# A change to a kernel

A Trainium2 kernel in Tile for eight cores. Each change is traced through the code before it is run; then its result is given, and at the end why.

## The inputs

From the reference program:

~~~python
kernel_name = 'mk_macaron_d1_jaxref_r4_f051a0'
~~~

The reference program's inputs, by name, type and shape, before any split over the cores:

~~~text
L0_attn_x: bfloat16 [1, 2048, 512]
L0_attn_wq: bfloat16 [512, 512]
L0_attn_wk: bfloat16 [512, 128]
L0_attn_wv: bfloat16 [512, 128]
L0_attn_wo: bfloat16 [512, 512]
L0_ffn_router_w: bfloat16 [8, 512]
L0_ffn_w1: bfloat16 [8, 512, 256]
L0_ffn_w2: bfloat16 [8, 512, 256]
L0_ffn_w3: bfloat16 [8, 256, 512]
~~~

## The kernel

This version passes the check below.

~~~python
import math
import ml_dtypes
import numpy as np
from concourse import bass, mybir
F = mybir.dt.float32
B = mybir.dt.bfloat16
AF = mybir.ActivationFunctionType
AL = mybir.AluOpType
ENG = mybir.EngineType
T, D, QH, KVH, HD, G = 2048, 512, 16, 4, 32, 4
NE, DFF = 8, 256
NC_ = 8
TOK = T // NC_
P = 128
GROUPS = [list(range(8))]
EPS = 1e-5
def input_shard_spec():
    return {}
def _tables():
    freqs = 1.0 / 10000.0 ** (np.arange(0, HD, 2, dtype=np.float32) / HD)
    t = np.arange(T, dtype=np.float32)
    ang = t[:, None] * freqs[None, :]
    cos = np.tile(np.cos(ang), (1, 2))
    sin = np.tile(np.sin(ang), (1, 2))
    cs = np.zeros((NC_, P, 2 * TOK + 16), np.float32)
    for c in range(NC_):
        tok = 8 * np.arange(TOK) + c
        cs[c, :, :TOK] = np.tile(cos[tok].T, (4, 1))
        cs[c, :, TOK:2 * TOK] = np.tile(sin[tok].T, (4, 1))
        p = np.arange(P)
        tk = 8 * (p % 16) + p // 16
        tq = 8 * np.arange(16) + c
        cs[c, :, 2 * TOK:] = (tk[:, None] <= tq[None, :])
    rot = np.zeros((P, 2 * P), np.float32)
    rot[:, :P] = np.eye(P)
    for g in range(4):
        for d in range(16):
            rot[g * 32 + d + 16, P + g * 32 + d] = -1.0
            rot[g * 32 + d, P + g * 32 + d + 16] = 1.0
    bf = ml_dtypes.bfloat16
    return cs.astype(bf), rot.astype(bf)
def kernel(tc, ins, outs):
    nc = tc.nc
    out = outs[0]
    x = ins["L0_attn_x"]
    cs_np, rot_np = _tables()
    cs_d = nc.inline_tensor(cs_np, name="rope_mask_tables")
    rot_d = nc.inline_tensor(rot_np, name="rot_ident")
    pid = nc.sync.partition_id()
    from contextlib import ExitStack
    with ExitStack() as es:
        cst = es.enter_context(tc.sbuf_pool(name="cst", bufs=1))
        wk_ = es.enter_context(tc.sbuf_pool(name="wrk", bufs=2))
        ps = es.enter_context(tc.psum_pool(name="ps", bufs=1))
        es1 = ExitStack()
        ps1 = es1.enter_context(tc.psum_pool(name="ps1", bufs=1))
        xr = x[0].rearrange("(j r) d -> r j d", r=NC_)
        xin = [cst.tile([P, D], B, name=f"xin{t}") for t in range(2)]
        w1 = [cst.tile([P, 4, DFF], B, name=f"w1_{e}") for e in range(NE)]
        w2 = [cst.tile([P, 4, DFF], B, name=f"w2_{e}") for e in range(NE)]
        w3 = [cst.tile([P, 2, D], B, name=f"w3_{e}") for e in range(NE)]
        src = [(w1, "L0_ffn_w1"), (w2, "L0_ffn_w2"), (w3, "L0_ffn_w3")]
        def load_w(eng, i, e):
            tl, nm = src[i]
            eng.dma_start(out=tl[e][:], in_=ins[nm][e].rearrange("(k p) f -> p k f", p=P))
        ri = cst.tile([P, 2 * P], B, name="ri")
        rw = cst.tile([NE, D], B, name="rw")
        load_w(nc.scalar, 0, 0)
        nc.scalar.dma_start(out=ri[:], in_=rot_d[:, :])
        nc.scalar.dma_start(out=rw[:], in_=ins["L0_ffn_router_w"][:, :])
        for t in range(2):
            nc.sync.dma_start(out=xin[t][:], in_=xr[bass.ds(pid, 1), t * P:(t + 1) * P, :].rearrange("o p d -> (o p) d"))
        load_w(nc.sync, 1, 0)
        load_w(nc.sync, 2, 0)
        for e in range(1, NE):
            for i in range(3):
                load_w(nc.sync, i, e)
        wk = cst.tile([P, 4, P], B, name="wk")
        nc.sync.dma_start(out=wk[:], in_=ins["L0_attn_wk"].rearrange("(p k) f -> p k f", p=P))
        wv = cst.tile([P, 4, P], B, name="wv")
        nc.sync.dma_start(out=wv[:], in_=ins["L0_attn_wv"].rearrange("(p k) f -> p k f", p=P))
        cs = cst.tile([P, 2 * TOK + 16], B, name="cs")
        nc.sync.dma_start(out=cs[:], in_=cs_d[bass.ds(pid, 1), :, :].rearrange("o p d -> (o p) d"))
        wq = cst.tile([P, 4, D], B, name="wq")
        nc.sync.dma_start(out=wq[:], in_=ins["L0_attn_wq"].rearrange("(p k) f -> p k f", p=P))
        wo = cst.tile([P, 4, D], B, name="wo")
        nc.sync.dma_start(out=wo[:], in_=ins["L0_attn_wo"].rearrange("(k p) f -> p k f", p=P))
        es.enter_context(tc.manual_schedule(engines={ENG.PE, ENG.Activation, ENG.DVE, ENG.Pool}))
        ident = ri[:, 0:P]
        rotm = ri[:, P:2 * P]
        mtile = lambda name, shape=(P, 512), dt=F: ps.tile(list(shape), dt, name=name, tag="m", bufs=2)
        nhalf = cst.tile([P, 1], F, name="nhalf")
        nc.gpsimd.memset(nhalf[:], -0.5)
        t8 = []
        for t in range(2):
            q_ = cst.tile([P, 8], F, name=f"t8_{t}")
            nc.vector.memset(q_[:], 3.0e38)
            t8.append(q_)
        warm = cst.tile([P, D], B, name="warm")
        nc.vector.memset(warm[:], 0.0)
        wps = mtile("wps")
        for i in range(11):
            nc.tensor.matmul(wps[:], warm[:, 0:P], warm[:], start=True, stop=True)
        KT = [cst.tile([P, 8, NC_, 16], B, name=f"KT{t}") for t in range(2)]
        VA = [cst.tile([P, 8, KVH * (HD + 1)], B, name=f"VA{t}") for t in range(2)]
        ev = [cst.tile([P, NC_, D], B, name=f"ev{t}") for t in range(2)]
        cc = es.enter_context(tc.collective(
            replica_groups=GROUPS, shared_outs=[a[:] for a in KT + VA + ev], sems=4))
        scopy, vcopy = nc.scalar.copy, nc.vector.tensor_copy
        def ln_stats(src):
            st = wk_.tile([P, 6], F, name="st", tag="st")
            mv = wk_.tile([P, 2], F, name="mv", tag="mv")
            ve = wk_.tile([P, 1], F, name="ve", tag="ve")
            rs = wk_.tile([P, 1], F, name="rs", tag="rs")
            nc.vector.bn_stats(st[:], src)
            nc.vector.bn_aggr(mv[:], st[:])
            nc.vector.tensor_scalar_add(ve[:], mv[:, 1:2], EPS)
            nc.gpsimd.tensor_tensor(rs[:], ve[:], nhalf[:], op=AL.pow)
            return src, mv, rs
        def ln_norm(st):
            src, mv, rs = st
            xn = wk_.tile([P, D], B, name="xn", tag="xn")
            nc.vector.tensor_scalar(xn[:], src, mv[:, 0:1], rs[:], op0=AL.subtract, op1=AL.mult)
            return xn
        def transpose_to(dst, xn, eng, strided=False):
            tp = mtile("tp", (P, 4, P), B)
            for k in range(4):
                nc.tensor.transpose(tp[:, k, :], xn[:, k::4] if strided else xn[:, k * P:(k + 1) * P], ident)
            eng(dst, tp[:])
        def router_logits(t, xnT):
            lg = mtile("lg", (P, NE))
            for k in range(4):
                nc.tensor.matmul(lg[:], xnT[:, k, :], rwT[:, k, :], start=(k == 0), stop=(k == 3))
            l = wk_.tile([P, NE], F, name="l", tag="l")
            nc.vector.tensor_copy(l[:], lg[:])
            return l
        def router_weights(t, l):
            m8 = wk_.tile([P, 8], F, name="m8", tag="m8")
            nc.vector.max(m8[:], l[:])
            mid = wk_.tile([P, 1], F, name="mid", tag="mid")
            nc.vector.tensor_scalar(mid[:], m8[:, 0:1], m8[:, 1:2], -0.5, op0=AL.add, op1=AL.mult)
            th = wk_.tile([P, NE], F, name="th", tag="th")
            nc.scalar.activation(th[:], l[:], AF.Tanh, bias=mid[:], scale=1.0)
            nc.vector.tensor_copy(t8[t][:, 0:2], m8[:, 0:2])
            r = wk_.tile([P, NE], F, name="r", tag="r")
            nc.vector.match_replace(r[:], t8[t][:], l[:], -3.0e38)
            sel = wk_.tile([P, NE], F, name="sel", tag="sel")
            nc.vector.tensor_tensor(sel[:], r[:], l[:], op=AL.not_equal)
            c0 = wk_.tile([P, NE], F, name="c0", tag="c0")
            nc.vector.scalar_tensor_tensor(c0[:], th[:], 1.0, sel[:], op0=AL.add, op1=AL.mult)
            c = wk_.tile([P, NE], B, name="c", tag="c")
            nc.vector.tensor_scalar(c[:], c0[:], 0.25, None, op0=AL.mult)
            return c
        def router_bcast(c, cb, eng):
            for h in range(2):
                cp = mtile("cp", (P, 4, P))
                for e in range(4):
                    nc.tensor.matmul(cp[:, e, :], c[:, 4 * h + e:4 * h + e + 1].to_broadcast([P, P]), ident, start=True, stop=True)
                eng(cb[:, 4 * h:4 * h + 4, :], cp[:])
        done = {}
        class Expert:
            def __init__(self, e, xnT, cb, pool, tag, bufs):
                n = self.n = P
                self.e, self.xnT, self.cb = e, xnT, cb
                self.gv = pool.tile([P, 2, 2, n], F, name="gv", tag=tag, bufs=bufs)
            def mms(self, i, w):
                for f in range(2):
                    for k in range(4):
                        nc.tensor.matmul(self.gv[:, i, f, :], w[:, k, f * P:(f + 1) * P], self.xnT[:, k, :], start=(k == 0), stop=(k == 3))
            def mm(self, i):
                self.mms(i, (w1, w2)[i][self.e])
                return self
            def project(self):
                return self.mm(0).mm(1).silu()
            def silu(self):
                n = self.n
                th = wk_.tile([P, 2, n], F, name="fth", tag=f"fth{n}", bufs=3)
                nc.scalar.activation(th[:], self.gv[:, 0], AF.Tanh, scale=0.5)
                self.u = wk_.tile([P, 2, n], B, name="fu", tag=f"fu{n}", bufs=4)
                nc.vector.scalar_tensor_tensor(self.u[:], th[:], 1.0, self.gv[:, 0], op0=AL.add, op1=AL.mult)
                return self
            def combine(self):
                n = self.n
                uc = wk_.tile([P, 2, n], B, name="fuc", tag=f"fuc{n}", bufs=3)
                nc.vector.tensor_mul(uc[:], self.u[:], self.cb.unsqueeze(1).to_broadcast([P, 2, n]))
                self.h = wk_.tile([P, 2, n], B, name="fh", tag=f"fh{n}", bufs=12)
                nc.vector.scalar_tensor_tensor(self.h[:], uc[:], 0.5, self.gv[:, 1], op0=AL.mult, op1=AL.mult)
                return self
            def all(self):
                return self.project().combine()
            def down(self, acc, o=0):
                e, i = self.e, done.setdefault(id(acc), [0, acc])
                for f in range(2):
                    nc.tensor.matmul(acc[:], self.h[:, f, o:o + P], w3[e][:, f, :], start=(i[0] == 0 and f == 0), stop=(i[0] == NE - 1 and f == 1))
                i[0] += 1
        def ptile(name, tag, bufs=2):
            return ps.tile([P, D], F, name=name, tag=tag, bufs=bufs)
        xnTj = cst.tile([P, 4, 2, P], B, name="xnTj")
        cbj = cst.tile([P, NE, 2, P], B, name="cbj")
        st = [ln_stats(xin[t][:]) for t in range(2)]
        xn = [ln_norm(s_) for s_ in st]
        rwT = cst.tile([P, 4, NE], B, name="rwT")
        rps = mtile("rps", (P, 4, NE), B)
        for k in range(4):
            nc.tensor.transpose(rps[:, k, :], rw[:, k * P:(k + 1) * P], ri[0:NE, 0:NE])
        nc.scalar.copy(rwT[:], rps[:])
        for t in range(2):
            transpose_to(xnTj[:, :, t, :], xn[t], scopy)
        pd = []
        for kb in range(8):
            t_ = cst.tile([P, 4, 4, P], B, name=f"pd{kb}")
            if kb:
                nc.gpsimd.memset(t_[:, :, :, 0:16 * kb], 0.0)
            pd.append(t_)
        vb = [cst.tile([P, KVH, HD + 1], B, name=f"vb{t}") for t in range(2)]
        for t in range(2):
            nc.gpsimd.memset(vb[t][:], 1.0)
        acc1 = [ptile(f"acc1{t}", "o") for t in range(2)]
        x1 = [cst.tile([P, D], F, name=f"x1_{t}") for t in range(2)]
        xnT2 = [cst.tile([P, 4, P], B, name=f"xnT2_{t}") for t in range(2)]
        def ffn1(e, t):
            return Expert(e, xnTj[:, :, t, :], cbj[:, e, t, :], ps1, "gv", 4)
        cw = [router_weights(t, router_logits(t, xnTj[:, :, t, :])) for t in range(2)]
        first = [ffn1(0, 0).project(), ffn1(0, 1).project()]
        router_bcast(cw[0], cbj[:, :, 0, :], scopy)
        first.append(ffn1(1, 0).mm(0))
        router_bcast(cw[1], cbj[:, :, 1, :], scopy)
        first[2].mm(1).silu()
        for ex in first:
            ex.combine()
        queue = [(first[0], 0), (first[1], 1), (first[2], 0)]
        for e, t in [(2, 0), (1, 1), (3, 0), (4, 0), (5, 0), (2, 1), (6, 0), (7, 0), (3, 1), (4, 1)]:
            queue.append((ffn1(e, t).all(), t))
            ex, u = queue.pop(0)
            ex.down(acc1[u])
            if len(queue) > 2 and (e, t) != (4, 1):
                ex, u = queue.pop(0)
                ex.down(acc1[u])
        while queue[0][1] == 0:
            ex, u = queue.pop(0)
            ex.down(acc1[u])
        def ln2_stats(t):
            nc.vector.tensor_add(x1[t][:], acc1[t][:], xin[t][:])
            return ln_norm(ln_stats(x1[t][:]))
        wkr = cst.tile([P, 4, KVH, 2, HD // 2], B, name="wkr")
        wkv = wk[:].rearrange("p k (g i d) -> p k g i d", g=4, i=2)
        for k in range(4):
            nc.gpsimd.tensor_scalar_mul(wkr[:, k, :, 0, :], wkv[:, k, :, 1, :], -1.0)
            nc.gpsimd.tensor_copy(wkr[:, k, :, 1, :], wkv[:, k, :, 0, :])
        xnA = ln2_stats(0)
        wqp = cst.tile([P, 4, 4, KVH, HD], B, name="wqp")
        for k in range(4):
            nc.vector.tensor_copy(wqp[:, k, :, :, :], wq[:, k, :].rearrange("p (g h d) -> p h g d", g=4, h=4))
        kT = [cst.tile([P, P], B, name=f"kT{t}") for t in range(2)]
        qT = [cst.tile([P, 4, P], B, name=f"qT{t}") for t in range(2)]
        def cos_sin(t):
            return cs[:, t * P:(t + 1) * P], cs[:, TOK + t * P:TOK + (t + 1) * P]
        def kv(t):
            X = xnT2[t]
            cosb, sinb = cos_sin(t)
            pk = ps.tile([P, 3, P], F, name="pk", tag="m", bufs=2)
            for i in range(3):
                for k in range(4):
                    if i == 2:
                        nc.tensor.matmul(pk[:, 2, :], X[:, k, :], wv[:, k, :], start=(k == 0), stop=(k == 3))
                    else:
                        w = wk[:, k, :] if i == 0 else wkr[:, k].rearrange("p g i d -> p (g i d)")
                        nc.tensor.matmul(pk[:, i, :], w, X[:, k, :], start=(k == 0), stop=(k == 3))
            ka = wk_.tile([P, P], F, name="ka", tag="ka")
            kb_ = wk_.tile([P, P], F, name="kb", tag="kb")
            nc.scalar.copy(vb[t][:, :, 0:HD], pk[:, 2, :].rearrange("p (g d) -> p g d", g=4))
            nc.vector.tensor_mul(ka[:], pk[:, 0, :], cosb)
            nc.vector.tensor_mul(kb_[:], pk[:, 1, :], sinb)
            nc.vector.tensor_add(kT[t][:], ka[:], kb_[:])
            n = cc.remote_dma_broadcast_einops(KT[t][:], kT[t][:], remote_sem=cc.sems[t], repeat="R p (k j) -> S p k R j", sizes={"k": 8})
            n += cc.remote_dma_broadcast_einops(VA[t][:], vb[t][:].rearrange("p g d -> p (g d)"), remote_sem=cc.sems[t], repeat="R (k j) f -> S (R j) k f", sizes={"k": 8})
            cc.wait_inc(cc.sems[t], n, acquire=[KT[t][:], VA[t][:]])
        def q_proj(t, eng):
            X = xnT2[t]
            pq = ps.tile([P, 4, P], F, name="pq", tag="m", bufs=2)
            for h in range(4):
                for k in range(4):
                    nc.tensor.matmul(pq[:, h, :], wqp[:, k, h].rearrange("p g d -> p (g d)"), X[:, k, :], start=(k == 0), stop=(k == 3))
            qb = wk_.tile([P, 4, P], B, name="qb", tag="qb")
            eng(qb[:], pq[:])
            return qb
        def q_rope(t, qb):
            cosb, sinb = cos_sin(t)
            pr = ps.tile([P, 4, P], F, name="pr", tag="m", bufs=2)
            nc.tensor.matmul(pr[:], rotm, qb[:], start=True, stop=True)
            a = wk_.tile([P, 4, P], B, name="ra", tag="ra")
            b_ = wk_.tile([P, 4, P], B, name="rb", tag="rb")
            nc.vector.tensor_mul(a[:], qb[:], cosb.unsqueeze(1).to_broadcast([P, 4, P]))
            nc.vector.tensor_mul(b_[:], pr[:], sinb.unsqueeze(1).to_broadcast([P, 4, P]))
            nc.vector.tensor_add(qT[t][:], a[:], b_[:])
        def ffn1_b(e):
            queue.append((ffn1(e, 1).all(), 1))
            queue.pop(0)[0].down(acc1[1])
        ffn1_b(5)
        transpose_to(xnT2[0][:], xnA, scopy, strided=True)
        ffn1_b(6)
        kv(0)
        qb = q_proj(0, scopy)
        ffn1_b(7)
        q_rope(0, qb)
        for ex, u in queue:
            ex.down(acc1[1])
        xnB = ln2_stats(1)
        es1.close()
        es2 = ExitStack()
        ps2 = es2.enter_context(tc.psum_pool(name="ps2", bufs=1))
        scale = 1.0 / math.sqrt(HD)
        mask = cs[:, 2 * TOK:2 * TOK + 16]
        osb = [cst.tile([P, D], B, name=f"osb{t}") for t in range(2)]
        x2 = [cst.tile([P, D], F, name=f"x2_{t}") for t in range(2)]
        xnT3 = [cst.tile([P, 4, P], B, name=f"xnT3_{t}") for t in range(2)]
        cb2 = [cst.tile([P, NE, P], B, name=f"cb2_{t}") for t in range(2)]
        def attention(t, order, extra):
            o = [ps.tile([P, 8, HD + 1], F, name=f"o{i}", tag="o", bufs=2) for i in range(2)]
            def scores(kb, pt, gp):
                lo = max(0, 16 * (kb - 8 * t))
                kt = KT[kb // 8]
                s = ps2.tile([P, 2, 4, P], F, name="sc", tag="s", bufs=2)
                for gi in range(2):
                    g = 2 * gp + gi
                    nc.tensor.matmul(
                        s[:, gi, :, lo:P],
                        kt[32 * g:32 * g + 32, kb % 8, :, :].rearrange("p r j -> p (r j)"),
                        qT[t][32 * g:32 * g + 32, :, lo:P],
                        start=True, stop=True, tile_position=(32 * g, 0))
                nc.scalar.activation(pt[:, 2 * gp:2 * gp + 2, :, lo:P], s[:, :, :, lo:P], AF.Exp, scale=scale)
                if kb >= 8 * t:
                    dg = pt[:, 2 * gp:2 * gp + 2, :, lo:lo + 16].rearrange("p g h j -> p (g h) j")
                    nc.vector.tensor_mul(dg, dg, mask.unsqueeze(1).to_broadcast([P, 8, 16]))
            def pv(kb, pt, gp):
                for h in range(8):
                    g = 2 * gp + h // 4
                    nc.tensor.matmul(o[gp][:, h, :], pt[:, g, h % 4, :], VA[kb // 8][:, kb % 8, g * (HD + 1):(g + 1) * (HD + 1)],
                                     start=(kb == order[0] and h == 0), stop=(kb == order[-1]), skip_group_check=True)
            prev = None
            for i, kb in enumerate(order):
                diag = kb >= 8 * t
                pt = pd[kb - 8 * t] if diag else wk_.tile([P, 4, 4, P], B, name="pt", tag="pt", bufs=3)
                scores(kb, pt, 0)
                if diag:
                    scores(kb, pt, 1)
                if prev:
                    pv(*prev, 0)
                if not diag:
                    extra(i, 0)
                    scores(kb, pt, 1)
                if prev:
                    pv(*prev, 1)
                if diag:
                    extra(i, 0)
                extra(i, 1)
                prev = (kb, pt)
            for gp in range(2):
                pv(*prev, gp)
            for i in range(2):
                rd = wk_.tile([P, 8, 1], F, name="rd", tag="rd")
                nc.vector.reciprocal(rd[:], o[i][:, :, HD:HD + 1])
                nc.vector.tensor_mul(osb[t][:, 256 * i:256 * i + 256].rearrange("p (h d) -> p h d", h=8), o[i][:, :, 0:HD], rd[:].to_broadcast([P, 8, HD]))
        def out_proj(t, eng):
            oT = wk_.tile([P, 4, P], B, name="oT", tag="oT")
            transpose_to(oT[:], osb[t], eng)
            return oT
        def out_proj2(t, oT):
            po = mtile("po")
            for k in range(4):
                nc.tensor.matmul(po[:], oT[:, k, :], wo[:, k, :], start=(k == 0), stop=(k == 3))
            nc.vector.tensor_add(x2[t][:], po[:], x1[t][:])
            return ln_norm(ln_stats(x2[t][:]))
        box = {}
        def extra_a(i, part):
            if part == 0:
                return
            if i == 1:
                transpose_to(xnT2[1][:], xnB, vcopy, strided=True)
            elif i == 2:
                kv(1)
            elif i == 3:
                box["qb"] = q_proj(1, vcopy)
            elif i == 4:
                q_rope(1, box["qb"])
        attention(0, list(range(8)), extra_a)
        ha = []
        def ffn2_a(e):
            return Expert(e, xnT3[0][:], cb2[0][:, e, :], ps, "m", 2)
        def extra_b(i, part):
            if i >= 9:
                if part == 0:
                    ha.append(ffn2_a(i - 9).mm(0))
                else:
                    ha[-1].mm(1).silu().combine()
                return
            if part == 0:
                return
            if i == 1:
                box["oT"] = out_proj(0, vcopy)
            elif i == 2:
                box["xn"] = out_proj2(0, box["oT"])
            elif i == 5:
                transpose_to(xnT3[0][:], box["xn"], vcopy)
            elif i == 6:
                box["c"] = router_weights(0, router_logits(0, xnT3[0][:]))
            elif i == 8:
                router_bcast(box["c"], cb2[0][:], vcopy)
        attention(1, [0] + list(range(8, 16)) + list(range(1, 8)), extra_b)
        es2.close()
        ps3 = es.enter_context(tc.psum_pool(name="ps3", bufs=1))
        yb = [cst.tile([P, D], B, name=f"yb{t}") for t in range(2)]
        ov = out[0].rearrange("(t p r) d -> t p r d", t=2, r=NC_)
        def finish(t, acc):
            nc.vector.tensor_add(yb[t][:], acc[:], x2[t][:])
            n = cc.remote_dma_broadcast_einops(ev[t][:], yb[t][:], remote_sem=cc.sems[2 + t], repeat="R p f -> S p R f")
            cc.wait_inc(cc.sems[2 + t], n, acquire=[ev[t][:]])
            nc.sync.dma_start(out=ov[t], in_=ev[t][:])
        accA = ps3.tile([P, D], F, name="accA", tag="acc", bufs=2)
        ha.append(ffn2_a(7).all())
        ha[0].down(accA)
        oT = out_proj(1, scopy)
        for e in range(1, 3):
            ha[e].down(accA)
        xnB = out_proj2(1, oT)
        for e in range(3, NE):
            ha[e].down(accA)
        transpose_to(xnT3[1][:], xnB, scopy)
        finish(0, accA)
        def ffn2_b(e):
            return Expert(e, xnT3[1][:], cb2[1][:, e, :], ps3 if e % 2 else ps, "gv" if e % 2 else "o", 2)
        cB = router_weights(1, router_logits(1, xnT3[1][:]))
        hb = [ffn2_b(e).project() for e in range(3)]
        router_bcast(cB, cb2[1][:], scopy)
        for ex in hb:
            ex.combine()
        accB = ps3.tile([P, D], F, name="accB", tag="acc", bufs=2)
        for e in range(3, NE):
            hb.append(ffn2_b(e).all())
            hb[e - 3].down(accB)
        for ex in hb[-3:]:
            ex.down(accB)
        finish(1, accB)
~~~

## The check

Each version is built for the chip and then run in the instruction-level simulator with its race detector on. The run must end, and the outputs must be finite and agree with the reference within bounds. A version can fail by a data race, a semaphore race, a deadlock, NaN or inf, wrong values, a read of memory that it has not written, or a refusal by the build. The simulator fills memory that was never written with NaN and refuses most reads of bytes that still belong to an earlier tile. Tile gives a tile its slot at its first write; tiles of one tag take their slots in the order in which the code first writes them, while other ready work may be reordered; a deadlock over slots is found when the kernel is built.

## Change 1, to the kernel above

~~~diff
--- before.py
+++ after.py
@@ -52,8 +52,6 @@
         cst = es.enter_context(tc.sbuf_pool(name="cst", bufs=1))
         wk_ = es.enter_context(tc.sbuf_pool(name="wrk", bufs=2))
         ps = es.enter_context(tc.psum_pool(name="ps", bufs=1))
-        es1 = ExitStack()
-        ps1 = es1.enter_context(tc.psum_pool(name="ps1", bufs=1))
         xr = x[0].rearrange("(j r) d -> r j d", r=NC_)
         xin = [cst.tile([P, D], B, name=f"xin{t}") for t in range(2)]
         w1 = [cst.tile([P, 4, DFF], B, name=f"w1_{e}") for e in range(NE)]
@@ -103,25 +101,29 @@
             nc.tensor.matmul(wps[:], warm[:, 0:P], warm[:], start=True, stop=True)
         KT = [cst.tile([P, 8, NC_, 16], B, name=f"KT{t}") for t in range(2)]
         VA = [cst.tile([P, 8, KVH * (HD + 1)], B, name=f"VA{t}") for t in range(2)]
-        ev = [cst.tile([P, NC_, D], B, name=f"ev{t}") for t in range(2)]
+        ev = [cst.tile([P, 2, NC_, 256], B, name=f"ev{t}") for t in range(2)]
         cc = es.enter_context(tc.collective(
-            replica_groups=GROUPS, shared_outs=[a[:] for a in KT + VA + ev], sems=4))
+            replica_groups=GROUPS, shared_outs=[a[:] for a in KT + VA + ev], sems=6))
         scopy, vcopy = nc.scalar.copy, nc.vector.tensor_copy
-        def ln_stats(src):
-            st = wk_.tile([P, 6], F, name="st", tag="st")
-            mv = wk_.tile([P, 2], F, name="mv", tag="mv")
-            ve = wk_.tile([P, 1], F, name="ve", tag="ve")
-            rs = wk_.tile([P, 1], F, name="rs", tag="rs")
-            nc.vector.bn_stats(st[:], src)
-            nc.vector.bn_aggr(mv[:], st[:])
-            nc.vector.tensor_scalar_add(ve[:], mv[:, 1:2], EPS)
-            nc.gpsimd.tensor_tensor(rs[:], ve[:], nhalf[:], op=AL.pow)
-            return src, mv, rs
-        def ln_norm(st):
-            src, mv, rs = st
-            xn = wk_.tile([P, D], B, name="xn", tag="xn")
-            nc.vector.tensor_scalar(xn[:], src, mv[:, 0:1], rs[:], op0=AL.subtract, op1=AL.mult)
-            return xn
+        class Norm:
+            def __init__(self, src):
+                self.src = src
+                self.mv = wk_.tile([P, 2], F, name="mv", tag="mv")
+                self.ve = wk_.tile([P, 1], F, name="ve", tag="ve")
+            def stats(self):
+                st = wk_.tile([P, 6], F, name="st", tag="st")
+                nc.vector.bn_stats(st[:], self.src)
+                nc.vector.bn_aggr(self.mv[:], st[:])
+                nc.vector.tensor_scalar_add(self.ve[:], self.mv[:, 1:2], EPS)
+                return self
+            def rstd(self):
+                self.rs = wk_.tile([P, 1], F, name="rs", tag="rs")
+                nc.gpsimd.tensor_tensor(self.rs[:], self.ve[:], nhalf[:], op=AL.pow)
+                return self
+            def scale(self):
+                self.xn = wk_.tile([P, D], B, name="xn", tag="xn")
+                nc.vector.tensor_scalar(self.xn[:], self.src, self.mv[:, 0:1], self.rs[:], op0=AL.subtract, op1=AL.mult)
+                return self
         def transpose_to(dst, xn, eng, strided=False):
             tp = mtile("tp", (P, 4, P), B)
             for k in range(4):
@@ -159,10 +161,10 @@
                 eng(cb[:, 4 * h:4 * h + 4, :], cp[:])
         done = {}
         class Expert:
-            def __init__(self, e, xnT, cb, pool, tag, bufs):
+            def __init__(self, e, xnT, cb, tag):
                 n = self.n = P
                 self.e, self.xnT, self.cb = e, xnT, cb
-                self.gv = pool.tile([P, 2, 2, n], F, name="gv", tag=tag, bufs=bufs)
+                self.gv = ps.tile([P, 2, 2, n], F, name="gv", tag=tag, bufs=2)
             def mms(self, i, w):
                 for f in range(2):
                     for k in range(4):
@@ -188,24 +190,41 @@
                 return self
             def all(self):
                 return self.project().combine()
-            def down(self, acc, o=0):
-                e, i = self.e, done.setdefault(id(acc), [0, acc])
+            def down(self, accs):
+                e, i = self.e, done.setdefault(id(accs), [0, accs])
+                n = D // len(accs)
+                for q, a in enumerate(accs):
+                    self.down_part(a, slice(q * n, q * n + n), i[0])
+                i[0] += 1
+            def down_part(self, a, c, i):
                 for f in range(2):
-                    nc.tensor.matmul(acc[:], self.h[:, f, o:o + P], w3[e][:, f, :], start=(i[0] == 0 and f == 0), stop=(i[0] == NE - 1 and f == 1))
-                i[0] += 1
+                    nc.tensor.matmul(a, self.h[:, f, :], w3[self.e][:, f, c], start=(i == 0 and f == 0), stop=(i == NE - 1 and f == 1))
         def ptile(name, tag, bufs=2):
             return ps.tile([P, D], F, name=name, tag=tag, bufs=bufs)
-        xnTj = cst.tile([P, 4, 2, P], B, name="xnTj")
-        cbj = cst.tile([P, NE, 2, P], B, name="cbj")
-        st = [ln_stats(xin[t][:]) for t in range(2)]
-        xn = [ln_norm(s_) for s_ in st]
+        xnTj = [cst.tile([P, 4, P], B, name=f"xnTj{t}") for t in range(2)]
+        cbj = [cst.tile([P, NE, P], B, name=f"cbj{t}") for t in range(2)]
+        def ffn1(e, t, tag="s"):
+            return Expert(e, xnTj[t][:], cbj[t][:, e, :], tag)
+        n0, n1 = [Norm(xin[t][:]) for t in range(2)]
+        n0.stats().rstd()
+        n1.stats().rstd()
+        n0.scale()
+        n1.scale()
         rwT = cst.tile([P, 4, NE], B, name="rwT")
         rps = mtile("rps", (P, 4, NE), B)
         for k in range(4):
             nc.tensor.transpose(rps[:, k, :], rw[:, k * P:(k + 1) * P], ri[0:NE, 0:NE])
         nc.scalar.copy(rwT[:], rps[:])
-        for t in range(2):
-            transpose_to(xnTj[:, :, t, :], xn[t], scopy)
+        transpose_to(xnTj[0][:], n0.xn, scopy)
+        l0 = router_logits(0, xnTj[0][:])
+        exA = ffn1(0, 0).mm(0)
+        transpose_to(xnTj[1][:], n1.xn, scopy)
+        c0 = router_weights(0, l0)
+        exA.mm(1).silu()
+        l1 = router_logits(1, xnTj[1][:])
+        c1 = router_weights(1, l1)
+        exB = ffn1(0, 1).project()
+        router_bcast(c0, cbj[0][:], scopy)
         pd = []
         for kb in range(8):
             t_ = cst.tile([P, 4, 4, P], B, name=f"pd{kb}")
@@ -215,39 +234,35 @@
         vb = [cst.tile([P, KVH, HD + 1], B, name=f"vb{t}") for t in range(2)]
         for t in range(2):
             nc.gpsimd.memset(vb[t][:], 1.0)
-        acc1 = [ptile(f"acc1{t}", "o") for t in range(2)]
+        acc1 = [[ptile(f"acc1{t}", "o")[:]] for t in range(2)]
         x1 = [cst.tile([P, D], F, name=f"x1_{t}") for t in range(2)]
         xnT2 = [cst.tile([P, 4, P], B, name=f"xnT2_{t}") for t in range(2)]
-        def ffn1(e, t):
-            return Expert(e, xnTj[:, :, t, :], cbj[:, e, t, :], ps1, "gv", 4)
-        cw = [router_weights(t, router_logits(t, xnTj[:, :, t, :])) for t in range(2)]
-        first = [ffn1(0, 0).project(), ffn1(0, 1).project()]
-        router_bcast(cw[0], cbj[:, :, 0, :], scopy)
-        first.append(ffn1(1, 0).mm(0))
-        router_bcast(cw[1], cbj[:, :, 1, :], scopy)
-        first[2].mm(1).silu()
-        for ex in first:
-            ex.combine()
-        queue = [(first[0], 0), (first[1], 1), (first[2], 0)]
-        for e, t in [(2, 0), (1, 1), (3, 0), (4, 0), (5, 0), (2, 1), (6, 0), (7, 0), (3, 1), (4, 1)]:
-            queue.append((ffn1(e, t).all(), t))
-            ex, u = queue.pop(0)
-            ex.down(acc1[u])
-            if len(queue) > 2 and (e, t) != (4, 1):
-                ex, u = queue.pop(0)
-                ex.down(acc1[u])
-        while queue[0][1] == 0:
-            ex, u = queue.pop(0)
-            ex.down(acc1[u])
-        def ln2_stats(t):
-            nc.vector.tensor_add(x1[t][:], acc1[t][:], xin[t][:])
-            return ln_norm(ln_stats(x1[t][:]))
+        exA.combine()
+        queue = [exA, ffn1(1, 0).project()]
+        router_bcast(c1, cbj[1][:], vcopy)
+        exB.combine()
+        queue[1].combine()
+        for e in range(2, NE):
+            queue.append(ffn1(e, 0).all())
+            queue.pop(0).down(acc1[0])
+        bq = [exB]
+        def ffn1_b(e):
+            bq.append(ffn1(e, 1).all())
+            bq.pop(0).down(acc1[1])
+        queue.pop(0).down(acc1[0])
+        bq.append(ffn1(1, 1).all())
+        queue.pop(0).down(acc1[0])
+        nc.vector.tensor_add(x1[0][:], acc1[0][0], xin[0][:])
+        nA = Norm(x1[0][:]).stats()
         wkr = cst.tile([P, 4, KVH, 2, HD // 2], B, name="wkr")
         wkv = wk[:].rearrange("p k (g i d) -> p k g i d", g=4, i=2)
         for k in range(4):
             nc.gpsimd.tensor_scalar_mul(wkr[:, k, :, 0, :], wkv[:, k, :, 1, :], -1.0)
             nc.gpsimd.tensor_copy(wkr[:, k, :, 1, :], wkv[:, k, :, 0, :])
-        xnA = ln2_stats(0)
+        nA.rstd()
+        ffn1_b(2)
+        nA.scale()
+        ffn1_b(3)
         wqp = cst.tile([P, 4, 4, KVH, HD], B, name="wqp")
         for k in range(4):
             nc.vector.tensor_copy(wqp[:, k, :, :, :], wq[:, k, :].rearrange("p (g h d) -> p h g d", g=4, h=4))
@@ -293,22 +308,18 @@
             nc.vector.tensor_mul(a[:], qb[:], cosb.unsqueeze(1).to_broadcast([P, 4, P]))
             nc.vector.tensor_mul(b_[:], pr[:], sinb.unsqueeze(1).to_broadcast([P, 4, P]))
             nc.vector.tensor_add(qT[t][:], a[:], b_[:])
-        def ffn1_b(e):
-            queue.append((ffn1(e, 1).all(), 1))
-            queue.pop(0)[0].down(acc1[1])
+        transpose_to(xnT2[0][:], nA.xn, scopy, strided=True)
+        ffn1_b(4)
+        kv(0)
         ffn1_b(5)
-        transpose_to(xnT2[0][:], xnA, scopy, strided=True)
+        qb = q_proj(0, scopy)
         ffn1_b(6)
-        kv(0)
-        qb = q_proj(0, scopy)
+        q_rope(0, qb)
         ffn1_b(7)
-        q_rope(0, qb)
-        for ex, u in queue:
+        for ex in bq:
             ex.down(acc1[1])
-        xnB = ln2_stats(1)
-        es1.close()
-        es2 = ExitStack()
-        ps2 = es2.enter_context(tc.psum_pool(name="ps2", bufs=1))
+        nc.vector.tensor_add(x1[1][:], acc1[1][0], xin[1][:])
+        nB = Norm(x1[1][:]).stats().rstd().scale()
         scale = 1.0 / math.sqrt(HD)
         mask = cs[:, 2 * TOK:2 * TOK + 16]
         osb = [cst.tile([P, D], B, name=f"osb{t}") for t in range(2)]
@@ -320,7 +331,7 @@
             def scores(kb, pt, gp):
                 lo = max(0, 16 * (kb - 8 * t))
                 kt = KT[kb // 8]
-                s = ps2.tile([P, 2, 4, P], F, name="sc", tag="s", bufs=2)
+                s = ps.tile([P, 2, 4, P], F, name="sc", tag="s", bufs=2)
                 for gi in range(2):
                     g = 2 * gp + gi
                     nc.tensor.matmul(
@@ -331,7 +342,7 @@
                 nc.scalar.activation(pt[:, 2 * gp:2 * gp + 2, :, lo:P], s[:, :, :, lo:P], AF.Exp, scale=scale)
                 if kb >= 8 * t:
                     dg = pt[:, 2 * gp:2 * gp + 2, :, lo:lo + 16].rearrange("p g h j -> p (g h) j")
-                    nc.vector.tensor_mul(dg, dg, mask.unsqueeze(1).to_broadcast([P, 8, 16]))
+                    nc.gpsimd.tensor_mul(dg, dg, mask.unsqueeze(1).to_broadcast([P, 8, 16]))
             def pv(kb, pt, gp):
                 for h in range(8):
                     g = 2 * gp + h // 4
@@ -370,13 +381,13 @@
             for k in range(4):
                 nc.tensor.matmul(po[:], oT[:, k, :], wo[:, k, :], start=(k == 0), stop=(k == 3))
             nc.vector.tensor_add(x2[t][:], po[:], x1[t][:])
-            return ln_norm(ln_stats(x2[t][:]))
+            return Norm(x2[t][:])
         box = {}
         def extra_a(i, part):
             if part == 0:
                 return
             if i == 1:
-                transpose_to(xnT2[1][:], xnB, vcopy, strided=True)
+                transpose_to(xnT2[1][:], nB.xn, vcopy, strided=True)
             elif i == 2:
                 kv(1)
             elif i == 3:
@@ -386,7 +397,7 @@
         attention(0, list(range(8)), extra_a)
         ha = []
         def ffn2_a(e):
-            return Expert(e, xnT3[0][:], cb2[0][:, e, :], ps, "m", 2)
+            return Expert(e, xnT3[0][:], cb2[0][:, e, :], "m")
         def extra_b(i, part):
             if i >= 9:
                 if part == 0:
@@ -396,48 +407,57 @@
                 return
             if part == 0:
                 return
-            if i == 1:
+            if i == 0:
                 box["oT"] = out_proj(0, vcopy)
+            elif i == 1:
+                box["n"] = out_proj2(0, box["oT"]).stats()
             elif i == 2:
-                box["xn"] = out_proj2(0, box["oT"])
+                box["n"].rstd()
+            elif i == 3:
+                box["n"].scale()
+            elif i == 4:
+                transpose_to(xnT3[0][:], box["n"].xn, vcopy)
             elif i == 5:
-                transpose_to(xnT3[0][:], box["xn"], vcopy)
+                box["l"] = router_logits(0, xnT3[0][:])
             elif i == 6:
-                box["c"] = router_weights(0, router_logits(0, xnT3[0][:]))
+                box["c"] = router_weights(0, box["l"])
             elif i == 8:
                 router_bcast(box["c"], cb2[0][:], vcopy)
         attention(1, [0] + list(range(8, 16)) + list(range(1, 8)), extra_b)
-        es2.close()
-        ps3 = es.enter_context(tc.psum_pool(name="ps3", bufs=1))
         yb = [cst.tile([P, D], B, name=f"yb{t}") for t in range(2)]
         ov = out[0].rearrange("(t p r) d -> t p r d", t=2, r=NC_)
-        def finish(t, acc):
-            nc.vector.tensor_add(yb[t][:], acc[:], x2[t][:])
-            n = cc.remote_dma_broadcast_einops(ev[t][:], yb[t][:], remote_sem=cc.sems[2 + t], repeat="R p f -> S p R f")
-            cc.wait_inc(cc.sems[2 + t], n, acquire=[ev[t][:]])
-            nc.sync.dma_start(out=ov[t], in_=ev[t][:])
-        accA = ps3.tile([P, D], F, name="accA", tag="acc", bufs=2)
+        def finish(t, acc, h, sem):
+            c = slice(256 * h, 256 * h + 256)
+            nc.vector.tensor_add(yb[t][:, c], acc, x2[t][:, c])
+            n = cc.remote_dma_broadcast_einops(ev[t][:, h], yb[t][:, c], remote_sem=cc.sems[sem], repeat="R p f -> S p R f")
+            cc.wait_inc(cc.sems[sem], n, acquire=[ev[t][:, h]])
+            nc.sync.dma_start(out=ov[t][:, :, c], in_=ev[t][:, h])
+        accA = [ptile("accA", "s")[:]]
         ha.append(ffn2_a(7).all())
         ha[0].down(accA)
         oT = out_proj(1, scopy)
         for e in range(1, 3):
             ha[e].down(accA)
-        xnB = out_proj2(1, oT)
+        nB = out_proj2(1, oT).stats().rstd().scale()
         for e in range(3, NE):
             ha[e].down(accA)
-        transpose_to(xnT3[1][:], xnB, scopy)
-        finish(0, accA)
+        transpose_to(xnT3[1][:], nB.xn, scopy)
+        for h in range(2):
+            finish(0, accA[0][:, 256 * h:256 * h + 256], h, 2 + h)
         def ffn2_b(e):
-            return Expert(e, xnT3[1][:], cb2[1][:, e, :], ps3 if e % 2 else ps, "gv" if e % 2 else "o", 2)
+            return Expert(e, xnT3[1][:], cb2[1][:, e, :], "s" if e == 2 else "m" if e in (4, 6) else "o")
         cB = router_weights(1, router_logits(1, xnT3[1][:]))
         hb = [ffn2_b(e).project() for e in range(3)]
         router_bcast(cB, cb2[1][:], scopy)
         for ex in hb:
             ex.combine()
-        accB = ps3.tile([P, D], F, name="accB", tag="acc", bufs=2)
+        accB2 = ps.tile([P, 2, 512], F, name="accB", tag="s", bufs=2)
+        accB = [accB2[:, h, 0:256] for h in range(2)]
         for e in range(3, NE):
             hb.append(ffn2_b(e).all())
             hb[e - 3].down(accB)
-        for ex in hb[-3:]:
+        for ex in hb[-3:-1]:
             ex.down(accB)
-        finish(1, accB)
+        for h in range(2):
+            hb[-1].down_part(accB[h], slice(256 * h, 256 * h + 256), NE - 1)
+            finish(1, accB[h], h, 4 + h)
~~~

### Trace

1. Hunks in order.
 - Pools `ps1`, `ps2` and `ps3` go. `ps` now holds tags "m", "o" and "s".
 - `ev` becomes `[P, 2, NC_, 256]` and `sems=6`.
 - `ln_stats`/`ln_norm` become class `Norm`.
 - `Expert` takes a tag. `down` takes a list of accumulators, with `down_part` per column slice.
 - `xnTj` and `cbj` become one tile per t, and the opening and FFN1 order is rewritten.
 - `sc` moves to `ps` tag "s".
 - The diagonal mask product moves to `nc.gpsimd`.
 - `extra_b` steps are shifted.
 - `finish` works per half h with sems 2 to 5. `accA` and `accB` take tag "s", and FFN2 of t=1 uses tags "o", "s" and "m".

2. PSUM space. Tag "m" has two slots of at most 2048 bytes: `wps` is 512 fp32, and `pk` is 1536 bytes. Tag "o" has two of 2048: `acc1` is 2048 bytes, and `o` is 8*33*4 = 1056. Tag "s" has two slots whose largest tiles, `sc` (2*4*128*4) and `accB2`, are 4096. The sum is 4096 + 4096 + 8192 = 16384 bytes per partition. The Trainium skill gives eight 2 KiB banks, so this fits exactly, provided no other PSUM pool is open. The three other pools are removed in the diff, with their closes. A first "s" tile of 2 KiB does not shrink the slot, since slots of a tag are sized to the largest tile.

3. Can tag "s" deadlock in the opening? First writes run `exA`, `exB`, `ffn1(1,0)`, `ffn1(2,0)`. The third needs `exA.gv` free. Its last reader is `exA.combine()`, printed before `ffn1(1, 0).project()`. That combine needs `cbj[0]`, filled by ACT after the `exB` tanh, and none of these depends on the third tile. The fourth needs `exB.gv` free. `exB.combine()` needs `c1` and `cbj[1]`, broadcast by PE after `ffn1(1,0)` and copied by DVE after that expert's `u`. Both stand before the loop `for e in range(2, NE)`. No cycle forms.

4. Tag "m" there runs `wps`, `rps`, `tp`, `lg`, `tp`, `lg` and four `cp` tiles. Each is copied out without waiting for a later "m" tile. ACT order is `rwT`, `xnTj[0]`, `xnTj[1]`, tanh of c0, tanh of `exA`, tanh of c1, tanh of `exB`, then the c0 copies. Each has its producer earlier on PE or DVE. That order is satisfiable.

5. Accumulation counts for FFN1. `queue` starts as two experts. Trips e=2 to 7 pop experts 0 to 5, and the two later pops take 6 and 7: eight downs, i from 0 to 7. `bq` holds `exB` and expert 1. `ffn1_b(2)` pops 0, `ffn1_b(3)` pops 1, through `ffn1_b(7)` popping 5. The final loop takes 6 and 7. Eight again, so `start` and `stop` each fire once. `done` stores the list itself, which prevents reuse of an id.

6. SBUF ring tiles: could `fu` (4), `fuc` (3) or `fh` (12) run out? At most three `u` values wait at once: `exA`, `exB`, `ffn1(1,0)`, and later `hb[0..2]`. `ha` keeps eight `h` values before `accA`, with the FFN1 ones consumed, and eight is below twelve. `mv`, `ve`, `rs` and `xn` have two slots. `n0` and `n1` use both, and both end with `scale()` and their transposes before `nA`'s `stats` or `scale` needs them.

7. `Norm` reads. `scale` uses `self.rs`, made in `rstd`, which reads `ve` from `stats`. For the box norm, i=1 calls stats, i=2 rstd, i=3 scale, i=4 transposes, i=5 takes logits, i=6 weights, i=8 broadcasts. Expert 0 of FFN2 first reads `cb2[0]` at i=9. `out_proj` at i=0 reads `osb[0]`, written at the close of `attention(0)`. Every producer precedes its reader.

8. Mask on Pool. `dg` is a slice of a `pd` tile and `mask` of `cs`, both SBUF, so the rule that GpSimd cannot touch PSUM is kept. ACT writes columns `lo:P`, Pool multiplies `lo:lo+16` in place, and PE reads afterwards; Tile's tracked dependencies supply the cross-engine waits. For kb=0, 3 and 7, lo is 0, 48 and 112, and the memset covers exactly the columns below. The neighbouring Pool operation, the pow in `rstd`, waits only on DVE. A wait for the KT[1] broadcast also needs no Pool mask of a later step, so there is no circle.

9. Does `sc` find its slots? Before `attention(0)`, all FFN1 experts have been combined. Each `sc` is released by its own Exp. Two matmuls per `sc` land in separate banks (gi picks 2048 bytes). The "o" tiles wait for both x1 additions, which are printed earlier.

10. FFN2 slots. `accA` takes an "s" slot once an old `sc` is done. Experts 0 and 1 of t=1 take "o", freed by the `osb` products. Expert 2 takes the other "s". `accB2` needs a free "s" slot: `accA` is released by the two `finish(0, ...)` additions, and `hb[2]` by its combine, both earlier in DVE order. Experts 3, 5, 7 use "o" after 0, 1, 3 have combined. Experts 4 and 6 use "m" after the `cp` copies. This closes too.

11. Do the two halves of `accB` clear each other's bits? The skill's PSUM page says `first_mm` clears the whole 2 KiB bank containing the output. `accB2[:, h, 0:256]` starts at byte 0 or 2048 of the slot, so each half has its own bank. `hb[0..6].down` uses i=0 to 6, and `down_part(..., NE - 1)` closes each half with i=7. DVE's addition of half 0 may overlap PE writing half 1, but in a different bank, so no collision.

12. `finish`. `ev[t][:, h]` is [128, 8, 256], `yb[t][:, c]` is [128, 256], and the pattern `R p f -> S p R f` matches. The output slice `ov[t][:, :, c]` is [128, 8, 256]. Halves are 4096 bytes apart in `ev` and disjoint. Sem indices are 2, 3, 4, 5, each used once, within six. The wait acquires exactly the half that the following store reads. The helper's handling of a sub-slice of a shared output is not printed.

13. Weighing: no fault was found in slots, counts, shapes or first writes. The riskiest access is the half-wise remote broadcast into `ev`; the separate semaphore per half and `acquire=[ev[t][:, h]]` close it. The forecast is that the version passes, with residual doubt over the full PSUM and the collective helper.

Verdict before the run: it passes the check (chance of passing: 84 in 100).

### Result

The version passed the check.

## Why change 1 passed

A near version deadlocked:

~~~text
concourse.bass_interp.DeadlockException: Deadlock detected!
Tile cp_1962 (needed by I-1963, InstMatmult from kernel.py::160) is waiting for a slot of tag 'm' of pool 'ps' (bufs=2); all of that tag's slots are held by gv_1899, gv_1941.
If the tiles on a line above must be live at the same time, raise bufs= for their tag or give some of them another tag.
Core 0, ins I-1964, InstMatmult from kernel.py::160 deadlocked waiting for instruction I-1963, InstMatmult from kernel.py::160 to start in instruction I-1964
Core 0, ins I-1965, InstMatmult from kernel.py::160 deadlocked waiting for instruction I-1964, InstMatmult from kernel.py::160 to start in instruction I-1965
[cut]
~~~

From that version to this one (the hunks that bear on the fault; 7 others are left out):

~~~diff
--- before.py
+++ after.py
@@ -441,7 +444,7 @@
         transpose_to(xnT3[1][:], nB.xn, scopy)
         for h in range(2):
-            finish(0, accA, h, 2 + h)
+            finish(0, accA[0][:, 256 * h:256 * h + 256], h, 2 + h)
         def ffn2_b(e):
-            return Expert(e, xnT3[1][:], cb2[1][:, e, :], "o" if e % 2 else "m")
+            return Expert(e, xnT3[1][:], cb2[1][:, e, :], "s" if e == 2 else "m" if e in (4, 6) else "o")
         cB = router_weights(1, router_logits(1, xnT3[1][:]))
         hb = [ffn2_b(e).project() for e in range(3)]
~~~

The easiest place to break is the second FFN for `t=1`. `hb = [ffn2_b(e).project() for e in range(3)]` puts three `gv` tiles in PSUM, and each keeps its slot until `combine` reads `self.gv[:, 1]`. `combine` also reads `cb2[1]`, which `router_bcast(cB, cb2[1][:], scopy)` fills through `cp` tiles of tag "m", two slots. So no more than one of the three may sit on "m".

The line that keeps this right is `"s" if e == 2 else "m" if e in (4, 6) else "o"`. Experts 0 and 1 take "o" and expert 2 takes "s". `cp` therefore finds "m" free, since `lg` is released by its copy to `l`. Experts 4 and 6 use "m" only after the combines of the first three.

The near version had `"o" if e % 2 else "m"`, so experts 0 and 2 both held "m". Its message has `cp_1962` waiting for tag 'm', held by `gv_1899` and `gv_1941`, which are `hb[0]` and `hb[2]`. Tiles and instructions share one count there (`cp_1962`, then I-1963). One expert with `project` takes 21 numbers: `gv`, 16 matmuls, `fth`, the tanh, `fu` and its product. From 1899 to 1941 is two experts, and from 1941 to 1962 is one, so `cp_1962` directly follows the third `project`. The holders wait for `cp`, and `cp` waits for the holders. The rule, from the code and the message: a tile may not wait for a slot whose holders need that tile's result to finish.

On a chip. No chip run of this version is shown, and a pass in the simulator leaves that open.

The trace in hindsight. The forecast was right. Step 10 decided it: it put experts 0 and 1 on "o", expert 2 on "s", and 4 and 6 on "m" after the `cp` copies. It never asked whether `cp` itself finds an "m" slot while `hb[0..2]` are pending, which is the risk the near version met; the slots it listed answer that.

Step 6 is false where it counts "`exA`, `exB`, `ffn1(1,0)`" as `u` values waiting at once. `exA.combine()` is printed before `ffn1(1, 0).project()`, so two wait there; the bound of three holds only for `hb[0..2]`. Step 4 is false where it says that each "m" tile is copied out: no line reads `wps`, whose slot needs only its warm-up matmuls to end, so the conclusion stands.

The pass settles both open doubts for the simulator: PSUM full at 16384 bytes, and the half-wise send into `ev`. Step 12 left the helper's handling of a sub-slice unread.

To carry over. When experts' PSUM tiles change tags, count for each broadcast or other tile between `project` and `combine` how many slots of its own tag the pending experts still hold; if they hold all of them and need that tile's result, the build deadlocks.
